# A change to a kernel

A Trainium2 kernel in Tile for eight cores. Each change is traced through the code before it is run; then its result is given, and at the end why.

## The inputs

From the reference program:

~~~python
kernel_name = 'mk_adaln_d1_jaxref_r8_b2a806'
~~~

The reference program's inputs, by name, type and shape, before any split over the cores:

~~~text
L0_attn_hidden_states: bfloat16 [2, 512, 512]
L0_attn_Wq: bfloat16 [512, 4096]
L0_attn_bq: bfloat16 [4096]
L0_attn_Wk: bfloat16 [512, 1024]
L0_attn_bk: bfloat16 [1024]
L0_attn_Wv: bfloat16 [512, 1024]
L0_attn_bv: bfloat16 [1024]
L0_attn_Wo: bfloat16 [4096, 512]
L0_attn_bo: bfloat16 [512]
L0_ffn_gate_w: bfloat16 [8, 512]
L0_ffn_base_w: bfloat16 [512, 512]
L0_ffn_base_b: bfloat16 [512]
L0_ffn_lora_A: bfloat16 [8, 16, 512]
L0_ffn_lora_B: bfloat16 [8, 512, 16]
L0_c: bfloat16 [2, 512]
L0_wmod: bfloat16 [512, 3072]
~~~

## The kernel

This version passes the check below.

~~~python
import contextlib
import numpy as np
import ml_dtypes
import concourse.bass as bass
import concourse.tile as tile
from concourse import mybir
from concourse.libnrt import (
    PhysicalAddress,
    get_dma_mask_from_physical,
    logical_to_physical_core_id,
)
BF = mybir.dt.bfloat16
F32 = mybir.dt.float32
ACTF = mybir.ActivationFunctionType
ALU = mybir.AluOpType
AX = mybir.AxisListType
ENG = mybir.EngineType
EPS = 1e-5
NH = 8
QS = 128.0 ** -0.5
BIG = 3.0e38
def input_shard_spec():
    hd = ("core_b", "hbm")
    return {
        "L0_attn_hidden_states": ("core_a", None, None),
        "L0_c": ("core_a", None),
        "L0_attn_Wq": (None, hd),
        "L0_attn_bq": (hd,),
        "L0_attn_Wk": (None, hd),
        "L0_attn_bk": (hd,),
        "L0_attn_Wv": (None, hd),
        "L0_attn_bv": (hd,),
        "L0_attn_Wo": (hd, None),
    }
def _tables():
    half = 64
    inv = 1.0 / 10000.0 ** (np.arange(half, dtype=np.float32) / half)
    ang = np.arange(512, dtype=np.float32)[None, :] * inv[:, None].astype(np.float32)
    c, s = np.cos(ang), np.sin(ang)
    bf = ml_dtypes.bfloat16
    ident = np.eye(128, dtype=np.float32)
    mask = np.where(np.arange(128)[None, :] <= np.arange(128)[:, None], 0.0, 1e30)
    cs = np.concatenate([np.concatenate([c, c]), np.concatenate([s, -s])], axis=1)
    mk = np.concatenate([np.zeros((128, 384)), mask], axis=1)
    return ident.astype(bf), cs.astype(bf), mk.astype(bf)
def kernel(tc, ins, outs):
    nc = tc.nc
    x, out = ins["L0_attn_hidden_states"], outs[0]
    ident_np, cs_np, mask_np = _tables()
    ident_d = nc.inline_tensor(ident_np, name="ident_d")
    cs_d = nc.inline_tensor(cs_np, name="cs_d")
    mask_d = nc.inline_tensor(mask_np, name="mask_d")
    with contextlib.ExitStack() as st:
        cst = st.enter_context(tc.sbuf_pool(name="cst", bufs=1))
        wk = st.enter_context(tc.sbuf_pool(name="wk", bufs=3))
        pw = st.enter_context(tc.sbuf_pool(name="pw", bufs=4))
        sm = st.enter_context(tc.sbuf_pool(name="sm", bufs=4))
        pss = st.enter_context(tc.psum_pool(name="pss", bufs=3))
        pst = st.enter_context(tc.psum_pool(name="pst", bufs=2))
        psa = st.enter_context(tc.psum_pool(name="psa", bufs=1))
        cpb = psa.tile([128, 512], F32, name="cpb")
        acc = [psa.tile([128, 2, 256], F32, name=f"acc{n}") for n in range(2)]
        def tp_half():
            return pst.tile([128, 512], BF, name="tp")
        pid = nc.sync.partition_id()
        xt = cst.tile([128, 4, 512], BF, name="xt")
        xi = x[0].rearrange("(i p) d -> p i d", p=128)
        c_rows = cst.tile([4, 128], BF, name="c_rows")
        ident = cst.tile([128, 128], BF, name="ident")
        wm1 = cst.tile([128, 4, 1024], BF, name="wm1")
        cs = cst.tile([128, 1024], BF, name="cs")
        maskt = cst.tile([128, 512], BF, name="maskt")
        wkt = cst.tile([128, 4, 256], BF, name="wkt")
        wqt = cst.tile([128, 4, 1024], BF, name="wqt")
        wvt = cst.tile([128, 4, 256], BF, name="wvt")
        b_rows = cst.tile([20, 128], BF, name="b_rows")
        wmod_v = ins["L0_wmod"].rearrange("(k p) n -> p k n", p=128)
        wq_v = ins["L0_attn_Wq"].rearrange("(k p) n -> p k n", p=128)
        nc.sync.dma_start(out=xt[:, 0, :], in_=xi[:, 0])
        nc.scalar.dma_start(out=c_rows[:], in_=ins["L0_c"][0].rearrange("(k p) -> k p", p=128))
        nc.scalar.dma_start(out=ident[:], in_=ident_d[:, :])
        nc.sync.dma_start(out=xt[:, 1, :], in_=xi[:, 1])
        nc.sync.dma_start(out=xt[:, 2:4, :], in_=xi[:, 2:4])
        nc.scalar.dma_start(out=wm1[:, :, 0:512], in_=wmod_v[:, :, 0:512])
        nc.sync.dma_start(out=wm1[:, :, 512:1024], in_=wmod_v[:, :, 512:1024])
        nc.sync.dma_start(out=wkt[:], in_=ins["L0_attn_Wk"].rearrange("(k p) n -> p k n", p=128))
        nc.sync.dma_start(out=wqt[:, :, 0:256], in_=wq_v[:, :, 0:256])
        nc.sync.dma_start(out=cs[:], in_=cs_d[:, :])
        nc.sync.dma_start(out=wvt[:], in_=ins["L0_attn_Wv"].rearrange("(k p) n -> p k n", p=128))
        for name, lo, n in (("L0_attn_bq", 0, 8), ("L0_attn_bk", 8, 2), ("L0_attn_bv", 10, 2),
                            ("L0_attn_bo", 12, 4), ("L0_ffn_base_b", 16, 4)):
            nc.gpsimd.dma_start(out=b_rows[lo:lo + n, :], in_=ins[name].rearrange("(k p) -> k p", p=128))
        nc.gpsimd.dma_start(out=maskt[:], in_=mask_d[:, :])
        nc.sync.dma_start(out=wqt[:, :, 256:1024], in_=wq_v[:, :, 256:1024])
        wot = cst.tile([128, 8, 512], BF, name="wot")
        nc.sync.dma_start(out=wot[:], in_=ins["L0_attn_Wo"].rearrange("(h p) n -> p h n", p=128))
        wm2 = cst.tile([128, 4, 2048], BF, name="wm2")
        nc.sync.dma_start(out=wm2[:], in_=wmod_v[:, :, 1024:3072])
        bw = cst.tile([128, 4, 512], BF, name="bw")
        nc.sync.dma_start(out=bw[:], in_=ins["L0_ffn_base_w"].rearrange("(o p) d -> p o d", p=128))
        la = cst.tile([128, 512], BF, name="la")
        nc.sync.dma_start(out=la[:], in_=ins["L0_ffn_lora_A"].rearrange("e r d -> (e r) d"))
        gw = cst.tile([8, 512], BF, name="gw")
        nc.sync.dma_start(out=gw[:], in_=ins["L0_ffn_gate_w"][:, :])
        lb = cst.tile([128, 4, 8, 16], BF, name="lb")
        for o in range(4):
            nc.sync.dma_start(out=lb[:, o], in_=ins["L0_ffn_lora_B"].rearrange("e (o p) r -> p o e r", p=128)[:, o])
        xo = cst.tile([128, 512], BF, name="xo")
        for g in range(2):
            nc.sync.dma_start(out=xo[g * 64:(g + 1) * 64, :],
                              in_=x[0, bass.ds((pid % 4) * 64 + (256 if g == 0 else 0), 64), :])
        C, S = cs[:, 0:512], cs[:, 512:1024]
        epst = cst.tile([128, 1], F32, name="epst")
        nc.vector.memset(epst[:], EPS)
        oneb = cst.tile([128, 128], BF, name="oneb")
        nc.vector.memset(oneb[:], 1.0 / 512.0)
        nc.scalar.preload_act_table_set("natural_log_exp_and_others")
        tx = [cst.tile([128, 4, 4, 64], BF, name=f"tx{g}") for g in range(2)]
        rx = [cst.tile([128, 4, 4, 64], BF, name=f"rx{g}") for g in range(2)]
        ysend = [cst.tile([64, 512], BF, name=f"ysend{g}") for g in range(2)]
        yall = [cst.tile([64, 8, 512], BF, name=f"yall{g}") for g in range(2)]
        ms = tc.manual_schedule()
        ms.__enter__()
        mv = cst.tile([128, 4, 2], F32, name="mv")
        rs = cst.tile([128, 4], F32, name="rs")
        silT = cst.tile([128, 4], BF, name="silT")
        xn = cst.tile([128, 4, 512], BF, name="xn")
        hT = cst.tile([128, 4, 512], BF, name="hT")
        def stats(i):
            stt = sm.tile([128, 6], F32, name="stt")
            nc.vector.bn_stats(stt[:], xt[:, i, :])
            nc.vector.bn_aggr(mv[:, i, :], stt[:])
        def rstd(i):
            nc.scalar.activation(rs[:, i:i + 2], mv[:, i:i + 2, 1], ACTF.Ln, bias=epst[:])
            nc.scalar.activation(rs[:, i:i + 2], rs[:, i:i + 2], ACTF.Exp, scale=-0.5)
        def norm(i):
            nc.vector.tensor_scalar(xn[:, i, :], xt[:, i, :], mv[:, i, 0:1], rs[:, i:i + 1],
                                    ALU.subtract, ALU.mult)
        def warm(n):
            for _ in range(n):
                nc.tensor.matmul(cpb[:, 0:128], lhsT=oneb[:], rhs=oneb[:], start=True, stop=True)
        hps = [pss.tile([128, 2, 512], BF, name="ps") for _ in range(2)]
        def xtrans(i):
            for k in range(4):
                nc.tensor.transpose(hps[k // 2][:, k % 2, i * 128:(i + 1) * 128],
                                    xn[:, i, k * 128:(k + 1) * 128], ident[:])
        warm(30)
        cT = tp_half()
        nc.tensor.transpose(cT[:, 0:4], c_rows[:], ident[0:4, 0:4])
        warm(16)
        e_c = sm.tile([128, 4], F32, name="e_c")
        nmr = cst.tile([128, 1], F32, name="nmr")
        nc.scalar.activation(e_c[:], cT[:, 0:4], ACTF.Exp, scale=-1.0)
        stats(0)
        stats(1)
        rstd(0)
        stats(2)
        stats(3)
        rstd(2)
        nc.vector.tensor_scalar_add(e_c[:], e_c[:], 1.0)
        nc.vector.reciprocal(e_c[:], e_c[:])
        nc.vector.tensor_tensor(silT[:], cT[:, 0:4], e_c[:], ALU.mult)
        norm(0)
        nc.vector.scalar_tensor_tensor(nmr[:], mv[:, 2, 0:1], -1.0, rs[:, 2:3], ALU.mult, ALU.mult)
        nc.scalar.activation(xn[:, 2, :], xt[:, 2, :], ACTF.Identity, bias=nmr[:], scale=rs[:, 2:3])
        norm(1)
        norm(3)
        warm(12)
        xtrans(0)
        xtrans(1)
        mod_ps = pss.tile([128, 8], F32, name="ps")
        for j in range(8):
            for k in range(4):
                nc.tensor.matmul(mod_ps[:, j:j + 1], lhsT=wm1[:, k, j * 128:(j + 1) * 128],
                                 rhs=silT[:, k:k + 1], start=(k == 0), stop=(k == 3))
        xtrans(3)
        xtrans(2)
        sa = cst.tile([128, 4], F32, name="sa")
        ca1 = cst.tile([128, 4], F32, name="ca1")
        nc.vector.tensor_copy(sa[:], mod_ps[:, 0:4])
        nc.vector.tensor_scalar_add(ca1[:], mod_ps[:, 4:8], 1.0)
        for k in range(4):
            tp = hps[k // 2][:, k % 2, :]
            if k < 2:
                nc.vector.tensor_scalar(hT[:, k, :], tp, ca1[:, k:k + 1], sa[:, k:k + 1], ALU.mult, ALU.add)
            else:
                nc.scalar.activation(hT[:, k, :], tp, ACTF.Identity, bias=sa[:, k:k + 1], scale=ca1[:, k:k + 1])
        bp = tp_half()
        nc.tensor.transpose(bp[:, 0:20], b_rows[:], ident[0:20, 0:20])
        bT = cst.tile([128, 20], F32, name="bT")
        nc.vector.tensor_copy(bT[:], bp[:, 0:20])
        bqs = cst.tile([128, 8], F32, name="bqs")
        nc.vector.tensor_scalar_mul(bqs[:], bT[:, 0:8], -QS)
        ms.__exit__(None, None, None)
        region = []
        def manual(*engines):
            if region:
                region.pop().__exit__(None, None, None)
            if engines:
                region.append(tc.manual_schedule(engines=set(engines)))
                region[0].__enter__()
        manual(ENG.PE, ENG.Pool)
        kr = cst.tile([128, 2, 512], BF, name="kr")
        qr = cst.tile([128, NH, 512], BF, name="qr")
        vt = cst.tile([128, 4, 2, 128], BF, name="vt")
        def rope(dst, ps, bias, scale, fast):
            qb = wk.tile([128, 512], BF, name="qb")
            t1 = wk.tile([128, 512], BF, name="t1")
            t2 = wk.tile([128, 512], BF, name="t2")
            e = nc.vector if fast else nc.gpsimd
            def first():
                nc.scalar.activation(qb[:], ps, ACTF.Identity, bias=bias, scale=scale)
                e.tensor_tensor(t1[:], qb[:], C, ALU.mult)
            def second():
                nc.vector.tensor_tensor(t2[0:64, :], qb[64:128, :], S[64:128, :], ALU.mult)
                nc.vector.tensor_tensor(t2[64:128, :], qb[0:64, :], S[0:64, :], ALU.mult)
                e.tensor_tensor(dst, t1[:], t2[:], ALU.add)
            return [first, second]
        def proj(wt, col):
            ps = pss.tile([128, 512], F32, name="ps")
            for k in (0, 2, 1, 3):
                nc.tensor.matmul(ps[:], lhsT=wt[:, k, col:col + 128], rhs=hT[:, k, :],
                                 start=(k == 0), stop=(k == 3))
            return ps
        def proj_k(g, fast=False):
            ps = proj(wkt, g * 128)
            return rope(kr[:, g, :], ps[:], bT[:, 8 + g:9 + g], 1.0, fast)
        def proj_q(h, fast=False):
            ps = proj(wqt, h * 128)
            return rope(qr[:, h, :], ps[:], bqs[:, h:h + 1], -QS, fast)
        def proj_v(i2):
            ps = pss.tile([128, 512], F32, name="ps")
            for i in (2 * i2, 2 * i2 + 1):
                for k in range(4):
                    nc.tensor.matmul(ps[:, (i % 2) * 256:(i % 2 + 1) * 256],
                                     lhsT=hT[:, k, i * 128:(i + 1) * 128], rhs=wvt[:, k, :],
                                     start=(k == 0), stop=(k == 3))
            nc.scalar.copy(vt[:, 2 * i2:2 * i2 + 2, :, :], ps[:].rearrange("p (i g n) -> p i g n", i=2, g=2))
        mdx = cst.tile([128, 16], F32, name="mdx")
        gb2 = cst.tile([128, 4], F32, name="gb2")
        gabo = cst.tile([128, 4], F32, name="gabo")
        gbb = cst.tile([128, 4], F32, name="gbb")
        bwT = cst.tile([128, 4, 512], BF, name="bwT")
        lgT = cst.tile([128, 4, 136], BF, name="lgT")
        lbT = cst.tile([128, 512], BF, name="lbT")
        xr = cst.tile([128, 4, 128], F32, name="xr")
        gbv = cst.tile([128, 4], F32, name="gbv")
        cbs = cst.tile([128, 4, 33], BF, name="cbs")
        nc.gpsimd.memset(cbs[:], 0.0)
        one1 = cst.tile([33, 128], BF, name="one1")
        nc.gpsimd.memset(one1[:], 1.0)
        rowb = cst.tile([33, 512], BF, name="rowb")
        rowg = cst.tile([33, 136], BF, name="rowg")
        ga2 = cst.tile([64, 136], F32, name="ga2")
        mp = cpb[:, 272:288]
        def mod2_mm(part):
            for j in range(part * 4, part * 4 + 4):
                for k in range(4):
                    nc.tensor.matmul(mp[:, j:j + 1], lhsT=wm2[:, k, j * 128:(j + 1) * 128],
                                     rhs=silT[:, k:k + 1], start=(k == 0), stop=(k == 3))
        def mod2():
            sg = sm.tile([128, 16], F32, name="sg")
            ab = sm.tile([128, 16], F32, name="ab")
            nc.vector.tensor_scalar(sg[:], mp, 0.0, 0.5, ALU.is_ge, ALU.subtract)
            nc.vector.tensor_scalar_mul(ab[:], mp, -1.0)
            nc.vector.tensor_tensor(ab[:], ab[:], mp, ALU.max)
            nc.vector.tensor_scalar(ab[:], ab[:], 0.25, 2.0, ALU.max, ALU.mult)
            nc.vector.tensor_tensor(mdx[:], ab[:], sg[:], ALU.mult)
            nc.vector.tensor_copy(mdx[:, 4:8], mp[:, 4:8])
            nc.vector.tensor_scalar_add(mdx[:, 8:12], mp[:, 8:12], 1.0)
            nc.vector.tensor_scalar_mul(gb2[:], mdx[:, 12:16], 2.0)
            nc.vector.tensor_copy(cbs[:, :, 0], mdx[:, 8:12])
            nc.vector.tensor_copy(cbs[:, :, 32], mdx[:, 4:8])
            nc.vector.tensor_tensor(gabo[:], mdx[:, 0:4], bT[:, 12:16], ALU.mult)
            nc.vector.tensor_tensor(gbb[:], mdx[:, 12:16], bT[:, 16:20], ALU.mult)
        def gb_fold(o):
            lbo = lb[:, o].rearrange("p e r -> p (e r)")
            if o < 2:
                nc.vector.tensor_scalar_mul(bw[:, o, :], bw[:, o, :], mdx[:, 12 + o:13 + o])
                nc.vector.tensor_scalar_mul(lbo, lbo, gb2[:, o:o + 1])
            else:
                nc.gpsimd.tensor_tensor(bw[:, o, :], bw[:, o, :], mdx[:, 12 + o:13 + o].broadcast_to([128, 512]),
                                        ALU.mult)
                nc.gpsimd.tensor_tensor(lbo, lbo, gb2[:, o:o + 1].broadcast_to([128, 128]), ALU.mult)
        later = []
        def const_tp():
            return pst.tile([128, 512], BF, name="tp")
        def const_bw(k):
            tp = const_tp()
            for o in range(4):
                nc.tensor.transpose(tp[:, o * 128:(o + 1) * 128], bw[:, o, k * 128:(k + 1) * 128], ident[:])
            later.append(lambda: nc.vector.tensor_copy(bwT[:, k, :], tp[:]))
        def const_lora():
            tp = pst.tile([128, 544], BF, name="tp")
            for k in range(4):
                nc.tensor.transpose(tp[:, k * 128:(k + 1) * 128], la[:, k * 128:(k + 1) * 128], ident[:])
                nc.tensor.transpose(tp[:, 512 + k * 8:520 + k * 8], gw[:, k * 128:(k + 1) * 128], ident[0:8, 0:8])
            def rest():
                nc.scalar.copy(lgT[:, :, 0:128], tp[:, 0:512].rearrange("p (k e) -> p k e", k=4))
                nc.scalar.copy(lgT[:, :, 128:136], tp[:, 512:544].rearrange("p (k e) -> p k e", k=4))
            later.append(rest)
        def const_lb():
            tp = const_tp()
            for o in range(4):
                nc.tensor.transpose(tp[:, o * 128:(o + 1) * 128], lb[:, o].rearrange("p e r -> p (e r)"), ident[:])
            later.append(lambda: nc.vector.tensor_copy(lbT[:], tp[:]))
        def const_rowg():
            tp = pst.tile([128, 136], F32, name="tp")
            for k in range(4):
                nc.tensor.matmul(tp[0:33, :], lhsT=cbs[:, k, :], rhs=lgT[:, k, :], start=(k == 0), stop=(k == 3))
            later.append(lambda: nc.vector.tensor_copy(rowg[:], tp[0:33, :]))
        def const_rowb():
            tp = pst.tile([128, 512], F32, name="tp")
            for k in range(4):
                nc.tensor.matmul(tp[0:33, :], lhsT=cbs[:, k, :], rhs=bwT[:, k, :], start=(k == 0), stop=(k == 3))
            later.append(lambda: nc.scalar.copy(rowb[:], tp[0:33, :]))
        def const_rep():
            tp = pst.tile([128, 144], F32, name="tp")
            nc.tensor.matmul(tp[0:64, 0:136], lhsT=one1[32:33, 0:64], rhs=rowg[32:33, :], start=True, stop=True)
            for o in range(4):
                nc.tensor.matmul(tp[:, 136 + o:137 + o], lhsT=rowb[32:33, o * 128:(o + 1) * 128],
                                 rhs=one1[32:33, 0:1], start=True, stop=True)
            def rest():
                nc.vector.tensor_copy(ga2[:], tp[0:64, 0:136])
                nc.vector.tensor_tensor(gbv[:], tp[:, 136:140], gbb[:], ALU.add)
            later.append(rest)
        def const_x():
            tp = const_tp()
            for k in range(4):
                nc.tensor.transpose(tp[:, k * 128:(k + 1) * 128], xo[:, k * 128:(k + 1) * 128], ident[:])
            def rest():
                for k in range(4):
                    nc.scalar.activation(xr[:, k, :], tp[:, k * 128:(k + 1) * 128], ACTF.Identity,
                                         bias=gabo[:, k:k + 1])
            later.append(rest)
        class Unit:
            def __init__(self, h, tiles, grp):
                self.h, self.tiles, self.grp = h, tiles, grp
            def scores(self):
                h, g = self.h, self.h // 4
                n = len(self.tiles)
                self.off = [0] * n
                for a in range(1, n):
                    self.off[a] = self.off[a - 1] + (self.tiles[a - 1] + 1) * 128
                self.tot = self.off[-1] + (self.tiles[-1] + 1) * 128
                self.nm = sm.tile([128, 2], F32, name="nm")
                self.sl = sm.tile([128, 2], F32, name="sl")
                self.pr = pw.tile([128, 512], BF, name="pr")
                self.sp = pss.tile([128, 512], F32, name="ps")
                for a, i in enumerate(self.tiles):
                    L = (i + 1) * 128
                    nc.tensor.matmul(self.sp[:, self.off[a]:self.off[a] + L],
                                     lhsT=qr[:, h, i * 128:(i + 1) * 128], rhs=kr[:, g, 0:L],
                                     start=True, stop=True)
            def softmax(self):
                for a, i in enumerate(self.tiles):
                    L = (i + 1) * 128
                    s = self.sp[:, self.off[a]:self.off[a] + L]
                    nc.vector.tensor_tensor_reduce(s, s, maskt[:, 512 - L:512], 1.0, BIG, ALU.add, ALU.min,
                                                   self.nm[:, a:a + 1])
                for a, i in enumerate(self.tiles):
                    L = (i + 1) * 128
                    o = self.off[a]
                    nc.scalar.activation(self.pr[:, o:o + L], self.sp[:, o:o + L], ACTF.Exp, scale=-1.0,
                                         bias=self.nm[:, a:a + 1], accum_out=self.sl[:, a:a + 1])
            def norm(self):
                n = len(self.tiles)
                nc.vector.reciprocal(self.sl[:, 0:n], self.sl[:, 0:n])
                for a, i in enumerate(self.tiles):
                    p = self.pr[:, self.off[a]:self.off[a] + (i + 1) * 128]
                    nc.vector.tensor_scalar_mul(p, p, self.sl[:, a:a + 1])
            def transp_mm(self):
                self.tp = pst.tile([128, 512], BF, name="tp")
                self.pt = pw.tile([128, 512], BF, name="pt")
                at = [0, 1, 2, 3] if len(self.tiles) == 1 else [1, 2, 0]
                for j in range(self.tot // 128):
                    nc.tensor.transpose(self.tp[:, at[j] * 128:(at[j] + 1) * 128],
                                        self.pr[:, j * 128:(j + 1) * 128], ident[:])
            def transp_evac(self):
                nc.vector.tensor_copy(self.pt[:, 0:self.tot], self.tp[:, 0:self.tot])
            def pv(self):
                h, g = self.h, self.h // 4
                self.cp = cpb[:, 0:256]
                if len(self.tiles) == 1:
                    i = self.tiles[0]
                    for j in range(i + 1):
                        nc.tensor.matmul(self.cp[:, (i % 2) * 128:(i % 2 + 1) * 128], lhsT=vt[:, j, g, :],
                                         rhs=self.pt[:, j * 128:(j + 1) * 128], start=(j == 0), stop=(j == i))
                else:
                    nc.tensor.matmul(self.cp, lhsT=vt[:, 0, g, :], rhs=self.pt[:, 0:256], start=True, stop=False)
                    nc.tensor.matmul(self.cp[:, 128:256], lhsT=vt[:, 1, g, :], rhs=self.pt[:, 256:384],
                                     start=False, stop=True)
        ctx = {}
        def ctx_evac(u):
            g = u.h // 4
            c = wk.tile([128, 256], BF, name="ctx")
            nc.scalar.activation(c[:], u.cp, ACTF.Identity, bias=bT[:, 10 + g:11 + g])
            ctx[u.h] = c
        def wo(h):
            for n in range(4):
                nc.tensor.matmul(acc[n // 2][:, n % 2, :], lhsT=wot[:, h, n * 128:(n + 1) * 128], rhs=ctx[h][:],
                                 start=(h == 0 and n % 2 == 0), stop=(h == NH - 1 and n % 2 == 1))
        def acc_evac(g):
            for n in range(4):
                src = acc[n // 2][:, n % 2, :].rearrange("p (j t) -> p j t", j=4)
                if n < 2:
                    nc.scalar.activation(tx[g][:, :, n, :], src, ACTF.Copy, scale=mdx[:, n:n + 1])
                else:
                    nc.vector.tensor_scalar_mul(tx[g][:, :, n, :], src, mdx[:, n:n + 1])
        with tc.collective(replica_groups=[list(range(8))], sems=5,
                           shared_outs=[r[:] for r in rx] + [y[:] for y in yall]) as cc:
            def arms():
                for arm in tc.SwitchCoreId([ENG.Pool]):
                    chip = arm.logical - arm.logical % 8
                    yield arm, arm.logical % 8, [
                        logical_to_physical_core_id(chip + r, arm.node_id_4) for r in range(8)]
            def dst_of(arm, phys, ap, sem):
                pa = PhysicalAddress.from_phys(phys, node_id=arm.node_id_4)
                return bass.Dst(ap, rid=pa.rid, pnc=pa.pnc, write_sem=sem.sem)
            def exchange(g):
                for arm, me, phys in arms():
                    b, s = me // 4, me % 4
                    cc.remote_dma_fused([
                        bass.RemoteDMATransfer(
                            dma_engine_mask=0xF << (4 * (s ^ j)), src=tx[g][:, j],
                            dst=dst_of(arm, phys[4 * b + j], rx[g][:, s], cc.sems[g]))
                        for j in range(4)])
                cc.wait_inc(cc.sems[g], 16, acquire=[rx[g][:]])
            def y_sem(g, me):
                return cc.sems[2 + g + (me >= 4 and g)]
            def send_y(g):
                for arm, me, phys in arms():
                    if me:
                        cc.remote_dma_fused([bass.RemoteDMATransfer(
                            dma_engine_mask=get_dma_mask_from_physical(phys[me], phys[0]), src=ysend[g][:],
                            dst=dst_of(arm, phys[0], yall[g][:, me], y_sem(g, me)))])
            def wait_y(g, ranks=range(1, 8)):
                for arm, me, phys in arms():
                    if not me:
                        cc.wait_inc(y_sem(g, ranks[0]), sum(
                            get_dma_mask_from_physical(phys[r], phys[0]).bit_count() for r in ranks),
                            acquire=[yall[g][:, ranks[0]:ranks[-1] + 1]])
            def chain(g):
                tok = slice(g * 64, (g + 1) * 64)
                xp = pst.tile([128, 4, 64], F32, name="tp")
                for s in range(4):
                    nc.tensor.matmul(xp[:].rearrange("p k t -> p (k t)"), lhsT=ident[:],
                                     rhs=rx[g][:, s].rearrange("p k t -> p (k t)"), start=(s == 0), stop=(s == 3))
                x1 = sm.tile([128, 4, 64], BF, name="x1")
                nc.vector.tensor_tensor(x1[:], xp[:], xr[:, :, tok], ALU.add)
                sq = sm.tile([128, 4, 64], BF, name="sq")
                nc.vector.tensor_tensor(sq[:], x1[:], x1[:], ALU.mult)
                def bck(ap):
                    return ap.rearrange("p (k o) -> p k o", o=1).broadcast_to([128, 4, 64])
                x1s = sm.tile([128, 4, 64], BF, name="x1s")
                nc.vector.tensor_tensor(x1s[:], x1[:], bck(mdx[:, 8:12]), ALU.mult)
                x1c = sm.tile([128, 4, 64], BF, name="x1c")
                nc.gpsimd.tensor_tensor(x1c[:], x1[:], bck(gbv[:]), ALU.add)
                yield
                stp = pst.tile([128, 128], F32, name="tp")
                for k in range(4):
                    nc.tensor.matmul(stp[0:64, 0:1], lhsT=x1[:, k, :], rhs=oneb[:, 0:1], start=(k == 0), stop=(k == 3))
                for k in range(4):
                    nc.tensor.matmul(stp[0:1, 64:128], lhsT=oneb[:, 0:1], rhs=x1[:, k, :],
                                     start=(k == 0), stop=(k == 3))
                for k in range(4):
                    nc.tensor.matmul(stp[0:64, 1:2], lhsT=sq[:, k, :], rhs=oneb[:, 0:1], start=(k == 0), stop=(k == 3))
                rp = pss.tile([64, 512], F32, name="ps")
                for k in range(4):
                    nc.tensor.matmul(rp[:, k * 128:(k + 1) * 128], lhsT=x1c[:, k, :], rhs=ident[:],
                                     start=(k == 0), stop=(k == 3))
                nm = sm.tile([64, 1], F32, name="nm_")
                nc.vector.tensor_scalar_mul(nm[:], stp[0:64, 0:1], -1.0)
                epm = sm.tile([64, 1], F32, name="epm")
                nc.vector.tensor_scalar(epm[:], stp[0:64, 0:1], nm[:], EPS, ALU.mult, ALU.add)
                rstd = sm.tile([64, 1], F32, name="rstd")
                nc.scalar.activation(rstd[:], stp[0:64, 1:2], ACTF.Ln, bias=epm[:])
                nc.scalar.activation(rstd[:], rstd[:], ACTF.Exp, scale=-0.5)
                nmr_ = sm.tile([1, 64], BF, name="nmr_")
                nc.vector.tensor_scalar_mul(nmr_[:], stp[0:1, 64:128], -1.0)
                rr = sm.tile([64, 512], F32, name="rr")
                nc.scalar.copy(rr[:], rp[:])
                yield
                gp = pss.tile([128, 136], F32, name="ps")
                for k in range(4):
                    nc.tensor.matmul(gp[0:64, :], lhsT=x1s[:, k, :], rhs=lgT[:, k, :], start=(k == 0), stop=False)
                nc.tensor.matmul(gp[0:64, :], lhsT=nmr_[:], rhs=rowg[0:1, :], start=False, stop=True)
                yb = pss.tile([64, 512], F32, name="ps")
                for k in range(4):
                    nc.tensor.matmul(yb[:], lhsT=x1s[:, k, :], rhs=bwT[:, k, :], start=(k == 0), stop=False)
                nc.tensor.matmul(yb[:], lhsT=nmr_[:], rhs=rowb[0:1, :], start=False, stop=True)
                lg = sm.tile([64, 8], F32, name="lg")
                nc.vector.scalar_tensor_tensor(lg[:], gp[0:64, 128:136], rstd[:], ga2[:, 128:136], ALU.mult, ALU.add)
                low = sm.tile([64, 128], F32, name="low")
                nc.vector.scalar_tensor_tensor(low[:], gp[0:64, 0:128], rstd[:], ga2[:, 0:128], ALU.mult, ALU.add)
                m8 = sm.tile([64, 8], F32, name="m8")
                nc.vector.max(m8[:], lg[:])
                nm1 = sm.tile([64, 1], F32, name="nm1")
                nc.vector.tensor_scalar_mul(nm1[:], m8[:, 0:1], -1.0)
                ex = sm.tile([64, 8], F32, name="ex")
                nc.scalar.activation(ex[:], lg[:], ACTF.Exp, bias=nm1[:])
                def bcr(ap):
                    return ap.rearrange("p (e o) -> p e o", o=1).broadcast_to([64, 8, 16])
                ml = sm.tile([64, 8, 16], F32, name="ml")
                nc.vector.scalar_tensor_tensor(ml[:], bcr(lg[:]), m8[:, 1:2], low[:].rearrange("p (e r) -> p e r", e=8),
                                               ALU.is_ge, ALU.mult)
                lw = sm.tile([64, 8, 16], BF, name="lw")
                nc.vector.tensor_tensor(lw[:], ml[:], bcr(ex[:]), ALU.mult)
                yield
                tp = tp_half()
                nc.tensor.transpose(tp[:, 0:64], lw[:].rearrange("p e r -> p (e r)"), ident[0:64, 0:64])
                lwT = sm.tile([128, 64], BF, name="lwT")
                nc.scalar.copy(lwT[:], tp[:, 0:64])
                wg = sm.tile([64, 8], F32, name="wg")
                ws = sm.tile([64, 1], F32, name="ws")
                nc.vector.scalar_tensor_tensor(wg[:], lg[:], m8[:, 1:2], ex[:], ALU.is_ge, ALU.mult, accum_out=ws[:])
                rb = sm.tile([64, 512], F32, name="rb")
                nc.vector.scalar_tensor_tensor(rb[:], yb[:], rstd[:], rr[:], ALU.mult, ALU.add)
                nc.vector.reciprocal(ws[:], ws[:])
                yield
                yl = pss.tile([64, 512], F32, name="ps")
                nc.tensor.matmul(yl[:], lhsT=lwT[:], rhs=lbT[:], start=True, stop=True)
                nc.vector.scalar_tensor_tensor(ysend[g][:], yl[:], ws[:], rb[:], ALU.mult, ALU.add)
                send_y(g)
            adds = []
            def flush():
                for f in list(adds):
                    f.pop(0)()
                    if not f:
                        adds.remove(f)
            adds.append(proj_k(0, True))
            flush()
            adds.append(proj_q(0, True))
            flush()
            adds.append(proj_k(1))
            flush()
            proj_v(0)
            adds.append(proj_q(1, True))
            flush()
            proj_v(1)
            adds.append(proj_q(2))
            flush()
            manual(ENG.PE, ENG.Pool, ENG.DVE, ENG.Activation)
            ua = [Unit(h, [i], 0) for h in range(NH) for i in (3, 2)]
            ub = [Unit(h, [1, 0], 1) for h in range(NH)]
            units = ua + ub
            NU = len(units)
            units[0].scores()
            chA = None
            def consts(t):
                for o in {8: (0, 2), 9: (1, 3)}.get(t, ()):
                    gb_fold(o)
                if t == 10:
                    const_lora()
                if 11 <= t < 15:
                    const_bw(t - 11)
                if t == 15:
                    const_lb()
                if t == 16:
                    const_x()
                if t == 17:
                    const_rowg()
                if t == 18:
                    const_rowb()
                if t == 20:
                    const_rep()
            def last_of_head(t):
                return 0 <= t < NU and units[t].tiles[0] != 3
            def loop(t):
                if last_of_head(t - 4):
                    ctx_evac(units[t - 4])
                if t + 1 < NU:
                    units[t + 1].scores()
                if 0 <= t - 2 < NU:
                    units[t - 2].transp_mm()
                if 0 <= t - 3 < NU:
                    units[t - 3].pv()
                consts(t)
                if t < NU:
                    units[t].softmax()
                if 0 <= t - 1 < NU:
                    units[t - 1].norm()
                if 0 <= t - 2 < NU:
                    units[t - 2].transp_evac()
                flush()
                while later:
                    later.pop(0)()
                for u in {20: (), 21: units[16:18]}.get(t, units[max(t - 4, 0):max(t - 3, 0)]):
                    if u.tiles[0] != 3:
                        wo(u.h)
                        if u.h == NH - 1:
                            acc_evac(u.grp)
                            exchange(u.grp)
                if t % 2 == 0 and t // 2 + 3 < NH:
                    adds.append(proj_q(t // 2 + 3))
                if 3 <= t < 7:
                    mod2_mm(t - 3)
                if t == 6:
                    later.append(mod2)
            for t in range(NU):
                loop(t)
            manual(ENG.PE, ENG.Pool)
            ch = [chain(0), chain(1)]
            loop(NU)
            next(ch[0])
            loop(NU + 1)
            next(ch[0])
            loop(NU + 2)
            next(ch[0])
            loop(NU + 3)
            next(ch[0])
            warm(4)
            next(ch[0], None)
            manual(ENG.PE, ENG.Pool, ENG.DVE, ENG.Activation)
            warm(4)
            next(ch[1])
            warm(4)
            next(ch[1])
            wait_y(0)
            for _ in ch[1]:
                pass
            wait_y(1, range(1, 4))
            wait_y(1, range(4, 8))
        manual()
        ov = out.rearrange("b (g s p) d -> g p b s d", g=2, p=64)
        for arm in tc.SwitchCoreId([ENG.SP, ENG.Activation]):
            if arm.logical % 8 == 0:
                for g in range(2):
                    o = ov[1 - g]
                    nc.sync.dma_start(out=o[:, 0, 0], in_=ysend[g][:])
                    (nc.scalar if g else nc.sync).dma_start(out=o[:, 0, 1:4], in_=yall[g][:, 1:4])
                    nc.sync.dma_start(out=o[:, 1], in_=yall[g][:, 4:8])
~~~

## The check

Each version is built for the chip and then run in the instruction-level simulator with its race detector on. The run must end, and the outputs must be finite and agree with the reference within bounds. A version can fail by a data race, a semaphore race, a deadlock, NaN or inf, wrong values, a read of memory that it has not written, or a refusal by the build. The simulator fills memory that was never written with NaN and refuses most reads of bytes that still belong to an earlier tile. Tile gives a tile its slot at its first write; tiles of one tag take their slots in the order in which the code first writes them, while other ready work may be reordered; a deadlock over slots is found when the kernel is built. The race detector takes semaphore waits and drains, with what follows from them, as order. Queue order serves between TensorE's matmuls and transposes, except in the row-tile case below; on another engine it does not order a compute instruction's write after an earlier compute instruction's read, whatever the distance. It also counts as data races, when nothing orders them, two engines on one PSUM bank and 32-partition quadrant, reads included; two matmuls from different row tiles of one tiling mode into one bank and quadrant; and two Pool instructions in which different Q7 cores both read or both write the same 16 partitions, the cores being counted from each operand's start partition. A wait on an engine's compute instruction covers its earlier compute instructions. Most reads of SBUF or PSUM bytes last written under another tensor's name are refused, padding included.

## Change 1, to the kernel above

~~~diff
--- before.py
+++ after.py
@@ -289,7 +289,7 @@
             tp = const_tp()
             for o in range(4):
                 nc.tensor.transpose(tp[:, o * 128:(o + 1) * 128], bw[:, o, k * 128:(k + 1) * 128], ident[:])
-            later.append(lambda: nc.vector.tensor_copy(bwT[:, k, :], tp[:]))
+            later.append(lambda: (nc.scalar.copy if k % 2 else nc.vector.tensor_copy)(bwT[:, k, :], tp[:]))
         def const_lora():
             tp = pst.tile([128, 544], BF, name="tp")
             for k in range(4):
@@ -329,9 +329,10 @@
             for k in range(4):
                 nc.tensor.transpose(tp[:, k * 128:(k + 1) * 128], xo[:, k * 128:(k + 1) * 128], ident[:])
             def rest():
-                for k in range(4):
-                    nc.scalar.activation(xr[:, k, :], tp[:, k * 128:(k + 1) * 128], ACTF.Identity,
-                                         bias=gabo[:, k:k + 1])
+                xo_t = wk.tile([128, 4, 128], BF, name="qb")
+                nc.scalar.copy(xo_t[:].rearrange("p k t -> p (k t)"), tp[:])
+                nc.gpsimd.tensor_tensor(xr[:], xo_t[:], gabo[:].rearrange("p (k o) -> p k o", o=1)
+                                        .broadcast_to([128, 4, 128]), ALU.add)
             later.append(rest)
         class Unit:
             def __init__(self, h, tiles, grp):
@@ -377,7 +378,8 @@
                     nc.tensor.transpose(self.tp[:, at[j] * 128:(at[j] + 1) * 128],
                                         self.pr[:, j * 128:(j + 1) * 128], ident[:])
             def transp_evac(self):
-                nc.vector.tensor_copy(self.pt[:, 0:self.tot], self.tp[:, 0:self.tot])
+                copy = nc.scalar.copy if self.tiles == [2] else nc.vector.tensor_copy
+                copy(self.pt[:, 0:self.tot], self.tp[:, 0:self.tot])
             def pv(self):
                 h, g = self.h, self.h // 4
                 self.cp = cpb[:, 0:256]
@@ -548,15 +550,15 @@
             units[0].scores()
             chA = None
             def consts(t):
-                for o in {8: (0, 2), 9: (1, 3)}.get(t, ()):
+                for o in {7: (0, 2), 8: (1, 3)}.get(t, ()):
                     gb_fold(o)
-                if t == 10:
+                if t == 9:
                     const_lora()
-                if 11 <= t < 15:
-                    const_bw(t - 11)
+                if 10 <= t < 14:
+                    const_bw(t - 10)
+                if t == 14:
+                    const_lb()
                 if t == 15:
-                    const_lb()
-                if t == 16:
                     const_x()
                 if t == 17:
                     const_rowg()
@@ -593,9 +595,9 @@
                             exchange(u.grp)
                 if t % 2 == 0 and t // 2 + 3 < NH:
                     adds.append(proj_q(t // 2 + 3))
-                if 3 <= t < 7:
-                    mod2_mm(t - 3)
-                if t == 6:
+                for part in {3: (0,), 4: (1,), 5: (2, 3)}.get(t, ()):
+                    mod2_mm(part)
+                if t == 5:
                     later.append(mod2)
             for t in range(NU):
                 loop(t)
~~~

### Trace

1. The diff, hunk by hunk.
 - `const_bw`: the copy from `tp` (tag "tp", pool pst) to `bwT[:, k, :]` goes to ScalarE when k is odd.
 - `const_x`: `rest` copies `tp` to a new bf16 tile of tag "qb" (pool wk, 3 slots), and Pool adds broadcast `gabo` into `xr`.
 - `transp_evac`: units with tiles `[2]` copy `tp` to `pt` on ScalarE.
 - `consts`: `gb_fold` moves from t=8,9 to 7,8; lora 10 to 9; `const_bw` 11..14 to 10..13; lb 15 to 14; x 16 to 15; rowg 17, rowb 18 and rep 20 stay.
 - mod2: parts 2 and 3 both run at t=5, `mod2` is appended at t=5; it reads cpb columns 272:288.

2. `const_bw`. In `lambda: (nc.scalar.copy if k % 2 else nc.vector.tensor_copy)(bwT[:, k, :], tp[:])`, could k be stale? It is a parameter of `const_bw(k)`, so each call has its own. Both operands are [128, 512] bf16. ScalarE may read PSUM in any dtype at element alignment, and the output is SBUF. k=0,2 go to VectorE, k=1,3 to ScalarE, and each live `tp` tile occupies its own bank, passed on only after its reader, so the two engines never meet in one at the same time. Closed.

3. `const_x`, the slot. `xo_t = wk.tile([128, 4, 128], BF, name="qb")` is 1024 bytes per partition, equal to the rope's `[128, 512]` BF. The last ropes: `adds.append(proj_q(t // 2 + 3))` for even t with t//2+3 < 8, so t=0,2,4,6,8 give heads 3..7. Head 7 is appended at the end of t=8; `first` runs in `flush` at t=9, `second` at t=10. `rest` is appended in `consts(15)` and popped in `while later` of the same trip. All "qb" readers were written at t=10 or before, so the slot is released by earlier instructions: no cycle.

 The copy writes `xo_t[:].rearrange("p k t -> p (k t)")`, all 512 elements, from `tp[:]`, whose four transposes cover 0:512. Thus Pool reads no unwritten byte and none under an older name.

4. `const_x`, the Pool add. Operands: out `xr[:]` F32 [128,4,128], in0 `xo_t` bf16, in1 `gabo` [128,4] F32 viewed `p k o` and broadcast to [128,4,128]. All lie in SBUF, so the Trainium skill's ban on GpSimd in PSUM is met; that is what the ScalarE copy is for. The broadcast form is that of `bck`, which also feeds a bf16 and an F32 operand to `nc.gpsimd.tensor_tensor`. Partitions start at 0 for all three, so each Q7 core keeps its own 16 partitions. `gabo` is written by VectorE in `mod2`, at t=6 (step 6).

 Does Pool reach this before blocking? `exchange(0)`, with its `cc.wait_inc`, is issued when units[15] is in the slice `units[t-4:t-3]`, that is t=19. The add is at t=15, ahead of it on Pool. Readers of `xr` are in `chain`, created after t=23. Value: the transposed bf16 `xo` copied to bf16 is exact, then gains `gabo` in fp32, as before.

5. `transp_evac`. `self.tiles == [2]` holds for odd units 1..15; tot is 384, and the `at` list 0,1,2 fills `tp[:, 0:384]`. The copies run at t=3,5,..,17, within the region that fixes PE, Pool, DVE and Activation order.

 Could the ScalarE queue cycle? Trip t=5: ACT does `ctx_evac(units[1])`, then the exps of unit 5, then the copy for unit 3. Unit 5's exps need its scores, written in trip 4, and its DVE reduces. The copy needs `transp_mm` of unit 3, written earlier in trip 5. `pv(3)` at t=6 reads `pt` later. Every wait points backward in program order.

 The pst slots: a trip first writes the unit's `tp`, then at most one const `tp`; both are read out by the end of the trip. Two slots suffice at t=9..15 with the new spacing. Closed.

6. mod2 timing. `{3: (0,), 4: (1,), 5: (2, 3)}` gives columns 0..3, 4..7, then 8..15: all 16. `later.append(mod2)` at t=5 comes after that trip's `while later`, so `mod2` runs in trip 6. `consts(7)` then calls `gb_fold(0)` and `(2)`, and `consts(8)` calls 1 and 3: `mdx` and `gb2` are written first. Every element is folded once: keys 7 and 8 only.

7. cpb accumulation. Do mod2's `start=True` matmuls cut open groups of `pv` in the same bank? `pv(units[t-3])` completes its group in one call before `mod2_mm` at the trip's end, and each mod2 column completes four matmuls before the next begins. The Trainium skill states that `first_mm` clears bits, not data, so finished columns stay. Closed.

8. cpb between engines. The trips now run: t=6 `pv(units[3])` on PE, then `mod2` reads mp on VectorE; t=7 begins with `ctx_evac(units[3])` on ScalarE reading cpb[:, 0:256]. Formerly `ctx_evac(units[3])`, then `pv(units[4])`, then `mod2` followed each other, with a PE write between the two readers. Now VectorE and ScalarE reads of one bank are adjacent, with no data dependence. The Trainium skill says read against read of two engines on a bank and quadrant collides, so an order is needed.

 Both reads go through the one tensor `cpb`, and Tile serializes any same-bank pair of two engines within a tensor. The printed chain bears this out: `nc.scalar.activation(rstd[:], stp[0:64, 1:2], ACTF.Ln, ...)` and the later VectorE `nmr_` read of `stp[0:1, 64:128]` share bank and quadrant 0 with no data edge between them. ScalarE's read therefore waits for mod2; mod2 waits only for earlier work, so nothing cycles.

9. The shifted constants. lora at 9 needs `la`, `gw` only. `const_bw` at 10..13 transposes all four `bw[:, o]`, folded by t=8. lb at 14 follows the `lb` folds. rowg at 17 reads `lgT` (9) and `cbs` (6). rowb at 18 reads `bwT`, complete at 13. rep at 20 follows both. No read precedes its write. The in-place folds on VectorE and Pool concern different o.

10. Weighing. No new operand breaks an engine rule, slot use stays backward in program order, and arithmetic is unchanged apart from exact bf16 copies. The riskiest new access is the adjacent pair on cpb in step 8, closed by Tile's bank-level ordering within a tensor. The next is the reused "qb" tag, closed by the last rope stage at t=10. The forecast is a pass.

Verdict before the run: it passes the check (chance of passing: 88 in 100).

### Result

The version passed the check.

## Why change 1 passed

A near version read memory that it had not written, or went out of bounds:

~~~text
concourse.bass_interp.WorkerFailure: Worker process crashed during simulation: 1 (exit code 1), 2 (exit code 1), 3 (exit code 1), 4 (exit code 1), 5 (exit code 1), 6 (exit code 1), 7 (exit code 1), 8 (exit code 1)
Worker 1 raised RuntimeError: Attempt to read data for sbuf tensor mdx_344 (id: 51) accessed memory that's uninitialized
(The other workers' errors are in this exception's `raised`, and on stderr.)
~~~

From that version to this one:

~~~diff
--- before.py
+++ after.py
@@ -596,7 +596,7 @@
                 if t % 2 == 0 and t // 2 + 3 < NH:
                     adds.append(proj_q(t // 2 + 3))
-                if 3 <= t < 7:
-                    mod2_mm(t - 3)
-                if t == 6:
+                for part in {3: (0,), 4: (1,), 5: (2, 3)}.get(t, ()):
+                    mod2_mm(part)
+                if t == 5:
                     later.append(mod2)
             for t in range(NU):
~~~

The tightest point is `mod2` against `gb_fold`. The change pulls the first folds from t=8 to t=7, and each fold multiplies by `mdx[:, 12 + o:13 + o]` or `gb2[:, o:o + 1]`, both written only in `mod2`.

In `loop(t)`, `consts(t)` comes before `while later`, and `later.append(mod2)` stands at the end of the trip. So `mod2` runs one trip after it is appended.

With `if t == 5:` it runs in trip 6, ahead of `consts(7)`. The mapping `{3: (0,), 4: (1,), 5: (2, 3)}` has all 16 columns of `mp` computed by then.

The near version kept `if t == 6:`, so `mod2` ran in trip 7, after `gb_fold(0)` and `gb_fold(2)` in that same trip's `consts`. Those are the first printed reads of `mdx`, and the message names `mdx_344` as uninitialized. It does not name the reading instruction, but in the printed code only `gb_fold` reads `mdx` ahead of `mod2`.

The rule comes from the code and the message: a read traced before its write has no producer to wait for. In the kernel before the change, the folds at t=8 followed `mod2` in trip 7.

On a chip. No chip run of this version is shown, and a pass in the simulator leaves that open.

The trace in hindsight. The forecast was right. Step 6 decided it: it placed `mod2` in trip 6 and the first `gb_fold` in trip 7, which is exactly what the near version lacks. One premise is false: step 4 asks whether Pool reaches the add before blocking and takes the `cc.wait_inc` in `exchange(0)` as what would block it. That call by default only declares that the semaphore will gain a count and holds no engine; this core's later accesses to `rx[g]`, named in `acquire=`, wait. The add is safe there regardless. The pass settles the doubt in step 8 for the simulator: the adjacent VectorE and ScalarE reads of `cpb` raise no report. It also settles the "qb" reuse in step 3 and the two-slot "tp" use in step 5.

To carry over. When a schedule table moves a consumer one trip earlier, find the trip in which its deferred producer actually runs, counting whether the deferred list is drained before or after the consumer within a trip.
